# A change to a kernel

A Trainium2 kernel in raw Bass. Each change is traced through the code before it is run; then its result is given, and at the end why.

## The inputs

From the reference program:

~~~python
kernel_name = 'mk_hybrid_d2_jaxref_r8_c460b9'
~~~

The reference program's inputs, by name, type and shape:

~~~text
L0_attn_a_x: float32 [1, 2048, 256]
L0_attn_a_Wq: float32 [256, 256]
L0_attn_a_Wk: float32 [256, 256]
L0_attn_a_Wv: float32 [256, 256]
L0_attn_a_Wo: float32 [256, 256]
L0_attn_b_Wq: float32 [256, 256]
L0_attn_b_Wk: float32 [256, 256]
L0_attn_b_Wv: float32 [256, 256]
L0_attn_b_Wo: float32 [256, 256]
L0_ffn_w_gate: float32 [1024, 256]
L0_ffn_w_up: float32 [1024, 256]
L0_ffn_w_down: float32 [256, 1024]
L1_attn_a_W_attn: float32 [256, 768]
L1_attn_a_W_proj: float32 [256, 256]
L1_attn_a_lambda_q1: float32 [256]
L1_attn_a_lambda_k1: float32 [256]
L1_attn_a_lambda_q2: float32 [256]
L1_attn_a_lambda_k2: float32 [256]
L1_attn_b_Wkv: float32 [256, 64]
L1_attn_b_Wkup: float32 [64, 256]
L1_attn_b_Wvup: float32 [64, 256]
L1_attn_b_Wq: float32 [256, 256]
L1_attn_b_Wqr: float32 [256, 64]
L1_attn_b_Wkr: float32 [64, 64]
L1_attn_b_Wo: float32 [256, 256]
L1_ffn_weight: float32 [256, 256]
L1_ffn_scale: float32 [256]
~~~

## The kernel

This version passes the check below. Parts that the changes do not touch are left out, as marked.

~~~python
from contextlib import ExitStack
import numpy as np
import concourse.bass as bass
from concourse import mybir
F32 = mybir.dt.float32
F32R = mybir.dt.float32r
BF16 = mybir.dt.bfloat16
I32 = mybir.dt.int32
ALU = mybir.AluOpType
ACT = mybir.ActivationFunctionType
AX = mybir.AxisListType
P = 128
T, D, HID = 2048, 256, 1024
H, DH = 16, 16
NB = T // P
CH = 512
NC = T // CH
BPC = CH // P
KD = D // P
HG = 4
NG = H // HG
NP = HG // 2
VW = DH + 1
HALF = 64
SROWS = 3 * DH
KROWS = SROWS + 2
ROPE = 64
LATENT = 64
LN_EPS = 1e-5
EPS = 1e-7
LOWEST = -3.0e38
LAMBDA_INIT = 0.2
DIFF_SCALE = (D // H // 2) ** -0.5
MAX_NORM = 0.99
LAG = 2
SETS = 3
PAIRS = 2
SLOTS = 3
AR_RING = 5
STACK_STEP = 5
SLACK = 9.0
VALUES_FIRST = 2
REST_ORDER = (0, 1, 2, 3, 4, 5, 6, 7)
RESTS_FIRST = 2
REST_STEP = 2
class Count:
    def __init__(self, base=0):
        self.base, self.k = base, 0
    def next(self):
        self.k += 1
        return self.base + self.k
class Layer:
    def __init__(self, name, causal, zeros, rope, sem):
        self.name, self.causal, self.zeros, self.rope = name, causal, zeros, rope
        self.units, self.chunk_first, self.chunk_last = [], [], []
# ... lines 56 to 63 left out
        self.jobs = []
# ... lines 65 to 73 left out
        self.tiles = [(tb, i, s0, w) for g, p, tb, i, s0, w, _ in self.jobs if p == 0 and g == 0] if rope else []
# ... lines 75 to 79 left out
        self.stack_in = s("stack_in")
# ... lines 81 to 97 left out
    def place(self):
        n, self.slot_at, self.taken = 0, {}, []
        for step in self.steps:
            if step[0] in TAKES:
                self.slot_at[step] = [((n + i) % SLOTS, (n + i) // SLOTS + 1) for i in range(TAKES[step[0]])]
                n += TAKES[step[0]]
            self.taken.append([(i, (n - i + SLOTS - 1) // SLOTS) for i in range(SLOTS) if n > i])
    def diagonal(self, u):
        _, c, sb, off = self.units[u]
        return self.causal and sb >= BPC * c
    def plan(self):
        width = lambda u: (CH - self.units[u][3]) / CH
        ones, done_at, turned = [], [], None
        values = [] if self.causal else [(0.0, ("val", n)) for n in range(NB // 2)]
        ones, values = values[:VALUES_FIRST], values[VALUES_FIRST:]
        for n, (g, p, tb, i, s0, w, diag) in enumerate(self.jobs):
            if n and n % 2 == 0 and values:
# ... lines 115 to 126 left out
        done_at.append(sum(x[0] for x in ones))
# ... lines 128 to 130 left out
        def two(cost, *step):
            nonlocal run
            twos.append((cost, step))
            run += cost
# ... lines 135 to 149 left out
        def target(x):
            for (x0, y0), (x1, y1) in zip(hull, hull[1:]):
                if x <= x1:
                    return y0 + (y1 - y0) * (x - x0) / (x1 - x0)
            return total
# ... lines 155 to 184 left out
TAKES = {"max": 2, "mtr": 1, "otr": 1, "rope": 1, "rest": 1}
def build(nc, a, out):
    nc.disable_value_cache = True
    ctx = ExitStack()
    with ctx:
        def sb(name, shape, dt=F32):
            return ctx.enter_context(nc.sbuf_tensor(name, shape, dt))
        def sem(name):
            return ctx.enter_context(nc.semaphore(name))
        def sb_at(name, shape, dt, offset):
            return nc.alloc_sbuf_tensor_at(name, shape, dt, offset=offset)
        def next_offset():
            return (nc.sbuf_base + 31) // 32 * 32
        X = sb("X", [P, NB, D])
        HT = sb("HT", [P, NC, KD, CH])
        ON = HT[:].rearrange("p c k t -> p (c k t)").rearrange("p (b d) -> p b d", d=D)
        VO = sb("VO", [P, NB * H * VW + 2 * DH - VW])
        VALL = VO[:, 0:NB * H * VW].rearrange("p (b h d) -> p b h d", h=H, d=VW)
        VALUES = VALL[:, :, :, 0:DH]
        v_tile = lambda b, h: VO[:, (b * H + h) * VW:(b * H + h) * VW + 2 * DH]
        q_at = next_offset()
        QR = sb("QR", [P, 2 * NP * T], F32R)
        QF = sb_at("QF", [P, 2 * NP * T], F32, q_at)
        k_at = next_offset()
        KR = sb("KR", [P, 2 * NP * T], F32R)
        KF = sb_at("KF", [P, 2 * NP * T], F32, k_at)
        PF = sb("PF", [P, SETS * HG * CH])
        PT = PF[:].rearrange("p (u j t) -> p u j t", u=SETS, j=HG)
        wa_at = next_offset()
        WA = sb("WA", [P, 6144])
        RQ = sb_at("RQ", [P, 2, T], F32R, wa_at)
        wb_at = next_offset()
        WB = sb("WB", [P, 4096])
        RK = sb_at("RK", [P, 2, T], F32R, wb_at)
        WC = sb("WC", [P, 3072])
        MASK = sb("MASK", [P, CH], BF16)
        JUNK = sb("JUNK", [P, BPC * D], BF16)
        OS = sb("OS", [P, CH])
        IDF = sb("IDF", [P, P])
        ONE = sb("ONE", [P, 1])
        CNT = sb("CNT", [P, NB])
        CNTI = sb("CNTI", [P, NB], I32)
        ZLAST = sb("ZLAST", [P, 1])
        MP = sb("MP", [P, NC + 1, NC, 2 * NP * BPC])
        MX = sb("MX", [P, NC, 2 * NP * BPC])
        MRH = sb("MRH", [2 * NP * BPC, P], F32R)
        MRL = sb("MRL", [2 * NP * BPC, P], F32R)
        EM = sb("EM", [P, 2, BPC, HG])
        TV = sb("TV", [P, 2, BPC, HG, DH])
        TZ = sb("TZ", [P, 2, BPC, HG])
        RZ = sb("RZ", [P, BPC, HG])
        ST = sb("ST", [P, BPC, 6])
        MV = sb("MV", [P, BPC, 2])
        NW = sb("NW", [P, 8, BPC])
        LAM = sb("LAM", [P, 8])
        QSC = sb("QSC", [P, 1])
        SEL = sb("SEL", [P, 2])
        PS = ctx.enter_context(nc.psum_tensor("PS", [P, 8 * CH], F32))
        bank = lambda b, n=CH, o=0: PS[:, b * CH + o:b * CH + o + n]
        GT = QF[:, 0:4096].rearrange("p (m t) -> p m t", t=CH)
        LNH = QF[:, 4096:6144].rearrange("p (x b d) -> p x b d", x=2, d=D)
        OT = QF[:, 6144:8192].rearrange("p (x k t) -> p x k t", x=2, k=KD)
        TH = PF[:, 0:1024].rearrange("p (x t) -> p x t", x=2)
        TA = PF[:, 1024:2048].rearrange("p (x t) -> p x t", x=2)
        Y2 = PF[:, 2048:3072].rearrange("p (b d) -> p b d", d=D)
        CUM = PF[:, 2048:4096].rearrange("p (x k t) -> p x k t", x=2, k=KD)
        CKV = PF[0:LATENT, 3072:4096].rearrange("p (x t) -> p x t", x=2)
        VH = PF[:, 4096:5120].rearrange("p (k t) -> p k t", k=KD)
        VS = PF[:, 5120:6144].rearrange("p (x t) -> p x t", x=2)
        STG = PF[:, 4096:6144].rearrange("p (x i t) -> p x i t", x=2, i=2)
        UNDER = QF[:, 2 * NP * T // 2:2 * NP * T]
        FS = UNDER[:, 0:(NB - 1) * D].rearrange("p (b d) -> p b d", d=D)
        TRI = UNDER[:, (NB - 1) * D:(NB - 1) * D + P]
        ONES = UNDER[:, (NB - 1) * D + P:NB * D]
        VREST = [WC[:, BPC * D * c:BPC * D * (c + 1)].rearrange("p (b d) -> p b d", d=D) for c in range(NC - 1)]
        VREST.append(WB[:, 0:BPC * D].rearrange("p (b d) -> p b d", d=D))
        COS = KF[0:ROPE, 4096:4096 + T]
        SIN = KF[0:ROPE, 4096 + T:4096 + 2 * T]
        RA = WA[0:ROPE, 5120:6144].rearrange("p (x t) -> p x t", x=2)
        WGT = WA[:, 0:2048].rearrange("p (k m) -> p k m", k=KD)
        WUT = WA[:, 2048:4096].rearrange("p (k m) -> p k m", k=KD)
        WDT = WA[:, 4096:6144].rearrange("p (m d) -> p m d", d=D)
        sq = lambda w, o: w[:, o:o + KD * D].rearrange("p (k n) -> p k n", k=KD)
        W0 = {x: sq(WB, 512 * i) for i, x in enumerate(("q", "k", "v", "o"))}
        WL = {x: sq(WB, 2048 + 512 * i) for i, x in enumerate(("q", "k", "v", "o"))}
        WAT = WB[:, 0:1536].rearrange("p (k n) -> p k n", k=KD)
        W1A = {"q": sq(WB, 1536), "k": sq(WB, 2048), "v": WAT[:, :, 2 * D:3 * D], "o": sq(WA, 4096)}
        W2 = {"q": sq(WC, 0), "o": sq(WC, 512)}
        WN = sq(WC, 1024)
        SCALE = WC[:, 1536:1792]
        WKV = WC[:, 1792:1920].rearrange("p (k n) -> p k n", k=KD)
        WQR = [WC[:, 1920 + 128 * i:2048 + 128 * i].rearrange("p (k n) -> p k n", k=KD) for i in range(2)]
        WKR = [WC[0:LATENT, 2176 + 64 * i:2240 + 64 * i] for i in range(2)]
        WKUP = WC[0:LATENT, 2304:2560]
        WVUP = WC[0:LATENT, 2560:2816]
        AR = [WA[:, 4096 + CH * n:4096 + CH * (n + 1)] for n in range(4)] + [WC[:, 1792:2304]]
        NAT = {"gate": QF[:, 0:2048].rearrange("p (m d) -> p m d", d=D),
               "up": QF[:, 2048:4096].rearrange("p (m d) -> p m d", d=D),
               "down": QF[:, 6144:8192].rearrange("p (r m) -> p r m", r=KD)}
        NATL = {x: PF[:, 2048 + 512 * i:2048 + 512 * (i + 1)].rearrange("p (e d) -> p e d", e=KD) for i, x in enumerate(("q", "k", "v", "o"))}
        LV = WC[:, 2048:3072].rearrange("p (i d) -> p i d", d=D)
        L0 = Layer("a", True, True, False, sem)
        L1 = Layer("b", False, False, False, sem)
        L2 = Layer("c", True, False, True, sem)
        scr = {(L.name, w): nc.dram_tensor(f"parts_{L.name}_{w}", (2, D, T), F32, kind="Internal").ap()
               for L in (L0, L1, L2) for w in "qk"}
        scr_ar = nc.dram_tensor("rope_scores", (NB, P, T), F32, kind="Internal").ap()
        scr_r = {w: nc.dram_tensor(f"rope_parts_{w}", (2, ROPE, T), F32, kind="Internal").ap() for w in "qk"}
# ... lines 293 to 302 left out
        d_ready, d_free = sem("d_ready"), sem("d_free")
        a_ready, a_free = sem("a_ready"), sem("a_free")
# ... lines 305 to 307 left out
        high_ready = sem("high_ready")
# ... lines 309 to 313 left out
        parts_out = [sem("parts_out0"), sem("parts_out1")]
# ... lines 315 to 324 left out
        att = {"A": L0, "B": L1, "C": L2}
        def each(*kinds):
            return [(k, c) for k in kinds for c in range(NC)]
        def wave(*kinds):
            return [(kinds[i], c) for t in range(2 * len(kinds) + NC) for i in range(len(kinds)) for c in [t - 2 * i] if 0 <= c < NC]
        start = wave("in", "p0")
        start.insert(start.index(("p0", 0)) + 1, ("wt", 0))
        start.append(("rest", 0))
        PROGRAM = [("in", start), ("A", None), ("", wave("o0", "ffn", "lin", "ffn") + each("p1", "v1")), ("B", None),
                   ("", wave("o1", "hyp", "p2")), ("C", None), ("", wave("o2", "hypout"))]
        HAS_NORM = {"in", "o0", "ffn", "lin", "o1", "hyp", "o2"}
        OUTW = {"o0": W0["o"], "o1": W1A["o"], "o2": W2["o"], "lin": WL["o"]}
        PROJ = {"p0": (L0, W0, T ** -0.5), "p1": (L1, W1A, None), "p2": (L2, W2, (DH + ROPE) ** -0.5)}
        N_TRANSPOSED = 16
        BANKS = {"in": (0, 0), "wt": (0, N_TRANSPOSED), "rest": (0, 0), "p0": (4, 2), "p1": (4, 0), "v1": (0, 2), "p2": (8, 3), "o0": (2, 2), "o1": (2, 2), "o2": (2, 2),
                 "ffn": (18, 0), "lin": (6, 2), "hyp": (2, 0), "hypout": (2, 0)}
        D_COUNT, A_COUNT, HT_AT = {}, {}, []
        NORM_OF = {}
        d_total, a_total = 0, 0
        for kind, steps in PROGRAM:
# ... lines 345 to 365 left out
        L_KEY = {"a": "A", "b": "B", "c": "C"}
        block = ctx.enter_context(nc.Block())
        STACK_DMAS = 16 * 12
        ROW_DMAS = 16 * 8
        ROPE_DMAS = 16 * 8
        PARTS_ORDER = [("q", 0), ("q", 1), ("k", 0), ("k", 1)]
        N_CONST = 7
        ROPE_PARTS = ((0, 0), (0, 1), (1, 0))
        passed = {n: sem(f"passed_{n}") for n in ("sp", "pool", "dve")}
        def settled(name, engine):
            engine.sem_inc(passed[name], 1)
        @block.sync
        def _(sp):
# ... lines 379 to 389 left out
            for i, x in enumerate(("lq1", "lk1", "lq2", "lk2")):
                sp.dma_start(LV[:, i, :], a[x].partition_broadcast(P)).then_inc(lam_in, 16)
            sp.dma_start(SEL[:], a["rows"]).then_inc(lam_in, 16)
            parts, rope_parts = Count(), Count()
            parts_at = {}
            def project(kind, c, d0):
                L = PROJ[kind][0]
                t = slice(c * CH, (c + 1) * CH)
                tiles = [(scr[L.name, w][:, e * P:(e + 1) * P, t], P) for w, e in PARTS_ORDER]
                if L.rope:
                    tiles += [(scr_r[w][:, :, t], ROPE) for w in "qk"]
                for i, (dst, rows) in enumerate(tiles):
                    if i == 0 and c > 0:
                        parts_in_dram(L, c - 1)
                    n = parts.next() - 1
                    if rows == P:
                        sp.wait_ge(d_free, d0 + i + 1)
                    else:
                        sp.wait_ge(rope_split, rope_parts.next())
                    sp.dma_start(dst.rearrange("i f t -> f i t"), STG[0:rows, n % 2, :, :]).then_inc(parts_out[n % 2], 16)
                    if (kind, c, i) == ("p0", 1, 0):
                        sp.wait_ge(a_free, wt_done)
                        sp.wait_ge(const_ready, N_CONST)
                    if c > 0:
                        load_chunk(L, c - 1, range(3 * i // len(tiles), 3 * (i + 1) // len(tiles)))
                        if L.rope and i < 4:
                            load_rope(L, c - 1, range(i, i + 1))
                parts_at[L.name, c] = parts.k
            def load_stacks(L, group, parity, t=slice(0, T), pieces=range(3)):
                for n in pieces:
                    for dst, w, i in ((QR, "q", (0, 0, 1)[n]), (KR, "k", (0, 1, 0)[n])):
                        x = scr[L.name, w][i, bass.ds(group * (HG * DH), HG * DH), t].rearrange("(q h d) t -> h d q t", q=NP, h=2)
                        for h in range(2):
                            rows = slice(HALF * h + n * DH, HALF * h + (n + 1) * DH)
                            y = dst[rows, bass.ds(parity * (NP * T), NP * T)].bitcast(F32)
                            sp.dma_start(y.rearrange("d (q t) -> d q t", q=NP)[:, :, t], x[h]).then_inc(L.stack_in, 16)
            def parts_in_dram(L, c):
                for i in range(2):
                    sp.wait_ge(parts_out[i], 16 * ((parts_at[L.name, c] + 1 - i) // 2))
            def load_chunk(L, c, pieces=range(3)):
                if c > 0 and len(pieces) and pieces[0] == 0:
                    sp.wait_ge(L.stack_in, c * STACK_DMAS)
                load_stacks(L, 0, 0, slice(c * CH, (c + 1) * CH), pieces)
            def max_rows(L, parity, c, slot, uses):
                sp.wait_ge(L.slot_free[slot], uses)
                settled("sp", sp)
                for i, src in enumerate((MRH, MRL)):
                    for x in range(2 * NP):
                        h, q = x // NP, x % NP
                        row = HALF * h + SROWS + i
                        dst = QR[row:row + 1, bass.ds(parity * (NP * T) + (q * T + c * CH), CH)].bitcast(F32)
                        sp.dma_start(dst.rearrange("o (b t) -> o b t", t=P), src[x * BPC:(x + 1) * BPC, :].bitcast(F32))\
                            .then_inc(L.max_rows_in, 16)
            def ar_load(L, n):
                tb, i, s0, w = L.tiles[n % len(L.tiles)]
                sp.dma_start(AR[n % AR_RING][:, 0:w], scr_ar[tb, :, s0:s0 + w]).then_inc(ar_in[n % AR_RING], 16)
            def attention_steps(L):
                n_tiles = NG * len(L.tiles)
# ... lines 448 to 454 left out
                for at, step in enumerate(L.steps):
# ... lines 456 to 467 left out
                    if step[0] == "rope":
                        n = step[1]
                        tb, i, s0, w = L.tiles[n]
                        sp.wait_ge(ar_made, n + 1)
                        sp.dma_start(scr_ar[tb, :, s0:s0 + w], AR[n % AR_RING][:, 0:w]).then_inc(ar_out[n % AR_RING], 16)
                    if step[0] == "pv" and step[1] in stacks:
                        g, i = stacks[step[1]]
                        if i == 0:
                            if g > 1:
                                sp.wait_ge(L.pv_done, (g - 1) * L.n_group)
                            elif L.zeros:
                                for n in REST_ORDER:
                                    slot, uses = L.slot_at["rest", n][0]
                                    sp.wait_ge(L.slot_free[slot], uses)
                            sp.wait_ge(L.stack_in, (g - 1 + NC) * STACK_DMAS)
                            settled("sp", sp)
                        load_stacks(L, g, g & 1, pieces=range(i, i + 1))
            def load_rope(L, c, pieces=range(4)):
                if c > 0 and pieces[0] == 0:
                    sp.wait_ge(L.rope_in, c * ROPE_DMAS)
                t = slice(c * CH, (c + 1) * CH)
                for n in pieces:
                    dst, w, i = ((RQ, "q", 0), (RK, "k", 0), (RQ, "q", 1), (RK, "k", 1))[n]
                    for h in range(2):
                        sp.dma_start(dst[HALF * h:HALF * (h + 1), i, t].bitcast(F32), scr_r[w][i, :, t]).then_inc(L.rope_in, 16)
            def attention(L):
                parts_in_dram(L, NC - 1)
                if L.rope:
                    load_rope(L, NC - 1)
                load_chunk(L, NC - 1)
                if L.name == "b":
                    sp.wait_ge(d_free, D_COUNT["B"])
                    sp.dma_start(W1A["o"], km(a["proj"])).then_inc(wo1_in, 16)
                if L.rope:
                    half = NP * T
                    sp.dma_start(KR[SROWS:KROWS, half:2 * half].bitcast(F32), KR[SROWS:KROWS, 0:half].bitcast(F32)).then_inc(L.ones_in, 16)
                attention_steps(L)
            for kind, steps in PROGRAM:
# ... lines 506 to 522 left out
                for k, c, d0, a0 in steps:
# ... lines 524 to 526 left out
                    if (k, c) == ("p2", 0):
                        sp.wait_ge(L1.pv_done, L1.n_unit)
                        sp.dma_start(COS, a["cos"]).then_inc(rope_tab_in, 16)
                        sp.dma_start(SIN, a["sin"]).then_inc(rope_tab_in, 16)
                    if k in PROJ:
# ... lines 532 to 538 left out
        def _(pool):
            g_ = nc.gpsimd
            order = Count()
            def link(ins):
                ins.then_inc(gp, 1)
                pool.wait_ge(gp, order.next())
            consts = Count()
            def constant(ins):
                ins.then_inc(const_ready, 1)
                pool.wait_ge(const_ready, consts.next())
            link(g_.memset(IDF[:], 0.0))
            constant(g_.affine_select(out=IDF[:], in_=IDF[:], compare_op=ALU.not_equal, fill=1.0, base=0,
# ... lines 551 to 563 left out
            def suffixes():
                pool.wait_ge(a_free, rest_a0)
                link(g_.memset(TRI, 1.0))
                link(g_.affine_select(out=TRI, in_=TRI, compare_op=ALU.is_gt, fill=0.0, base=0,
                                      pattern=[[-1, P]], channel_multiplier=1))
                link(g_.memset(ONES, 1.0))
                sums = FS.rearrange("p b (h d) -> p b h d", d=DH)
                g_.tensor_copy(sums[:, NB - 2], VALUES[:, NB - 1]).then_inc(fs_ready, 1)
                for n, b in enumerate(range(NB - 3, -1, -1)):
                    pool.wait_ge(fs_ready, n + 1)
                    g_.tensor_tensor(sums[:, b], sums[:, b + 1], VALUES[:, b + 1], ALU.add).then_inc(fs_ready, 1)
# ... lines 575 to 598 left out
            for kind, steps in PROGRAM:
                if steps is None:
                    L = att[kind]
# ... lines 602 to 619 left out
        def _(pe):
            mm = nc.tensor.matmul
            nd, na = Count(), Count()
            def d_bank():
                n = nd.next() - 1
                if n >= 4:
                    pe.wait_ge(d_free, n - 3)
                return n % 4
            def a_bank():
                n = na.next() - 1
                if n >= 4:
                    pe.wait_ge(a_free, n - 3)
                return 4 + n % 4
            def over_k(dst, left, right, n=KD):
                for k in range(n):
                    ins = mm(dst, left(k), right(k), start=k == 0, stop=k == n - 1)
                return ins
            def rope_product(dst, h, left, l0, m, right, r0, n, r, start=True):
                rows = slice(HALF * h, HALF * (h + 1))
                i, k = ROPE_PARTS[r]
                return mm(dst, left[rows, i, l0:l0 + m], right[rows, k, r0:r0 + n], start=start and r == 0, stop=r == len(ROPE_PARTS) - 1)
# ... lines 641 to 659 left out
            def norm_transposes(n):
                pe.wait_ge(norm_ready, n + 1)
                for k in range(KD):
                    b = a_bank()
                    for i in range(BPC):
                        ins = nc.tensor.transpose(bank(b, P, i * P), LNH[:, n % 2, i, k * P:(k + 1) * P], IDF[:])
                    ins.then_inc(a_ready, 1)
            def token_major(left, right, n_k, ring, ready, wide=2):
                for h in range(BPC // 2):
                    b = ring()
                    for i in range(2):
                        ins = over_k(bank(b, D, i * D), lambda k: left(k, 2 * h + i), right, n_k)
                    ins.then_inc(ready, 1)
            def main(k, c, d0, a0):
# ... lines 674 to 680 left out
                if k not in ("o0", "o1", "o2"):
                    pe.wait_ge(a_free, HT_AT[norm_of[c]])
                if k in ("p0", "p1"):
                    L, W, _ = PROJ[k]
# ... lines 685 to 688 left out
                    for w, e in PARTS_ORDER:
# ... lines 690 to 693 left out
                if k == "p2":
                    L, W, _ = PROJ[k]
# ... lines 696 to 698 left out
                    for e in range(KD):
                        b = d_bank()
                        over_k(bank(b), lambda kk: W["q"][:, kk, e * P:(e + 1) * P], ht).then_inc(d_ready, 1)
                    pe.wait_ge(a_free, latent_done)
                    for e in range(KD):
                        b = d_bank()
# ... lines 705 to 742 left out
            def rest_product(x, n):
                for i in range(2):
                    b = 2 * n + i
                    dst = bank(x, D, i * D)
                    if b < NB - 1:
                        pe.wait_ge(fs_ready, NB - 1 - b)
                        mm(dst, ONES, FS[:, b], start=True, stop=False)
                    ins = mm(dst, TRI, VALUES[:, b], start=b == NB - 1, stop=True)
                return ins
            def max_pair(L, n, slots):
                g, p, tb, i, s0, w, diag = L.jobs[n]
                t0 = (g % 2 * NP + p) * T
                for h in range(2):
                    rows = slice(HALF * h, HALF * h + SROWS)
                    slot, uses = slots[h]
                    if uses > 1:
                        pe.wait_ge(L.slot_free[slot], uses - 1)
                    mm(bank(slot, w), QR[rows, t0 + tb * P:t0 + (tb + 1) * P], KR[rows, t0 + s0:t0 + s0 + w],
                       start=True, stop=True).then_inc(L.slot_ready[slot], 1)
            def attention(L):
                pe.wait_ge(d_free, D_COUNT[L_KEY[L.name]])
                pe.wait_ge(a_free, {"a": rest_a0, "b": v1_a0, "c": A_COUNT["C"]}[L.name])
                pe.wait_ge(const_ready, N_CONST)
                for step in L.steps:
                    if step in L.slot_at:
                        slots = L.slot_at[step]
                        slot, uses = slots[0]
                        if step[0] != "max" and uses > 1:
                            pe.wait_ge(L.slot_free[slot], uses - 1)
                    if step[0] == "rest":
                        rest_product(slot, step[1]).then_inc(L.slot_ready[slot], 1)
                    if step[0] == "rope":
                        tb, i, s0, w = L.tiles[step[1]]
                        if tb % BPC == 0 and i == 0:
                            pe.wait_ge(L.rope_in, (tb // BPC + 1) * ROPE_DMAS)
                        for part in range(len(ROPE_PARTS)):
                            ins = rope_product(bank(slot, w), step[1] % 2, RQ, tb * P, P, RK, s0, w, part)
                        ins.then_inc(L.slot_ready[slot], 1)
                    if step[0] == "max":
                        job = step[1]
                        g, _, tb, i = L.jobs[job][:4]
                        if (g, tb, L.jobs[job][1]) == (0, 0, 0) and not L.causal:
                            pe.wait_ge(L.stack_in, (i + 1) * STACK_DMAS)
                        if g > 0 and tb == 0 and i == 0 and L.jobs[job][1] == 0:
                            pe.wait_ge(L.stack_in, (NC + g) * STACK_DMAS)
                        if g == 0 and tb % BPC == 0 and i == 0 and L.jobs[job][1] == 0:
                            pe.wait_ge(L.stack_in, (tb // BPC + 1 if L.causal or tb == 0 else NC) * STACK_DMAS)
# ... lines 790 to 805 left out
                    if step[0] == "score":
# ... lines 807 to 811 left out
                        if not L.causal and (u, q) == (0, 0):
                            pe.wait_ge(a_free, A_COUNT["B"])
# ... lines 814 to 870 left out
        def _(act):
# ... lines 872 to 874 left out
            def take(dst, src_of, scale=1.0, rows=P):
                n = na.next() - 1
                act.wait_ge(a_ready, n + 1)
                src = src_of(4 + n % 4)
                if scale == 1.0:
                    return sc.copy(dst, src)
                return sc.mul(dst, src, scale)
            def weight_copies():
                for w in (WGT, WUT):
                    for k in range(KD):
                        for m in range(2):
                            take(w[:, k, m * CH:(m + 1) * CH], bank).then_inc(a_free, 1)
                for m in range(4):
                    take(WDT[:, 2 * m:2 * m + 2, :], lambda b: bank(b).rearrange("p (m d) -> p m d", d=D)).then_inc(a_free, 1)
                for w in ("q", "k", "v", "o"):
                    take(WL[w], lambda b: bank(b).rearrange("p (k e) -> p k e", k=KD)).then_inc(a_free, 1)
            def main(k, c, d0, a0):
                if k == "wt":
                    weight_copies()
                if k == "lin":
                    for e in range(KD):
                        n = c_v.next()
                        if n > 2:
                            act.wait_ge(v_used, n - 2)
                        take(VS[:, n % 2, :], bank).then_inc(a_free, 1)
                if k in ("o0", "o1", "o2"):
                    for kk in range(KD):
                        take(OT[:, c % 2, kk, :], bank, 1.0 - LAMBDA_INIT if k == "o1" else 1.0).then_inc(a_free, 1)
                if k == "p2":
                    take(CKV[:, c % 2, :], lambda b: bank(b)[0:LATENT]).then_inc(a_free, 1)
                if k == "rest":
                    act.wait_ge(lam_dots, 1)
                    sc.activation(LAM[:, 2:4], LAM[:, 4:6], ACT.Exp).then_inc(lam_exp, 1)
                if k in ("p0", "p1", "p2"):
                    L, W, scale = PROJ[k]
                    for i, (w, e) in enumerate(PARTS_ORDER):
                        if (w, scale, c, e) == ("q", None, 0, 0):
                            act.wait_ge(lam_done, 1)
                        factor = 1.0 if w == "k" else QSC[:] if scale is None else float(scale)
                        n = parts.next() - 1
                        if n >= 2:
                            act.wait_ge(parts_out[n % 2], 16 * (n // 2))
                        act.wait_ge(d_ready, d0 + i + 1)
                        sc.activation(STG[:, n % 2, 0, :].bitcast(F32R), bank((d0 + i) % 4), ACT.Copy, scale=factor).then_inc(high_ready, 1)
                    if L.rope:
                        for _ in "qk":
                            n = parts.next() - 1
                            act.wait_ge(parts_out[n % 2], 16 * (n // 2))
                            act.wait_ge(rope_ready, rope_parts.next())
                            sc.copy(STG[0:ROPE, n % 2, 0, :].bitcast(F32R), TH[0:ROPE, n % 2, :]).then_inc(high_ready, 1)
                    if (k, c) == ("p0", 0):
                        act.wait_ge(const_ready, N_CONST)
                    for h in range(0 if k == "p1" else 2):
                        b0 = BPC * c + 2 * h
                        take(VALUES[:, b0:b0 + 2].rearrange("p b h d -> p (b h) d"),
                             lambda b: bank(b).rearrange("p (x d) -> p x d", d=DH)).then_inc(a_free, 1)
                if k == "ffn":
                    for m in range(HID // P):
                        n = c_tanh.next()
                        act.wait_ge(d_ready, d0 + 2 * m + 1)
                        if n > 2:
                            act.wait_ge(d_free, gates[n - 3])
                        gates.append(d0 + 2 * m + 1)
                        sc.activation(TH[:, n % 2, :], bank((d0 + 2 * m) % 4), ACT.Tanh, scale=0.5).then_inc(tanh_ready, 1)
                if k in ("hyp", "hypout"):
                    act.wait_ge(n2_ready, c_n2.next())
                    sc.activation(NW[:, 5, :], NW[:, 4, :], ACT.Tanh).then_inc(n2_tanh, 1)
            parts, rope_parts = Count(), Count()
            def norm_copies(c):
                for k in range(KD):
                    take(HT[:, c, k, :], bank).then_inc(a_free, 1)
            gates = []
            for kind, steps in PROGRAM:
                if steps is None:
                    L = att[kind]
# ... lines 950 to 992 left out
        def _(dve):
# ... lines 994 to 997 left out
            def link(*ins):
                for i in ins:
                    i.then_inc(vc, 1)
                    order.k += 1
                dve.wait_ge(vc, order.k)
            def bank_in():
                n = nd.next() - 1
                dve.wait_ge(d_ready, n + 1)
                return n % 4
            def rsqrt(dst, src, tmp):
                link(v.tensor_scalar(dst.bitcast(I32), src.bitcast(I32), 1, None, ALU.logical_shift_right))
                link(v.tensor_scalar(dst.bitcast(I32), dst.bitcast(I32), -1.0, float(0x5F3759DF), ALU.mult, ALU.add))
                for _ in range(3):
                    link(v.scalar_tensor_tensor(out=tmp, in0=dst, scalar=-0.5, in1=src, op0=ALU.mult, op1=ALU.mult))
                    link(v.tensor_tensor(tmp, tmp, dst, ALU.mult))
                    link(v.scalar_tensor_tensor(out=dst, in0=tmp, scalar=1.5, in1=dst, op0=ALU.add, op1=ALU.mult))
            norms = Count()
            def norm(c):
                n = norms.next() - 1
                link(*[v.bn_stats(ST[:, i, :], X[:, BPC * c + i, :]) for i in range(BPC)])
                link(*[v.bn_aggr(MV[:, i, :], ST[:, i, :]) for i in range(BPC)])
                link(v.tensor_scalar(NW[:, 0, :], MV[:, :, 1], LN_EPS, None, ALU.add))
                rsqrt(NW[:, 1, :], NW[:, 0, :], NW[:, 2, :])
                if n >= 2:
                    dve.wait_ge(a_free, HT_AT[n - 2])
                for i in range(BPC):
                    ins = v.tensor_scalar(LNH[:, n % 2, i, :], X[:, BPC * c + i, :], MV[:, i, 0:1], NW[:, 1, i:i + 1],
                                          ALU.subtract, ALU.mult)
                ins.then_inc(norm_ready, 1)
            def residual(c):
                for h in range(2):
                    b = bank_in()
                    x = X[:, BPC * c + 2 * h:BPC * c + 2 * h + 2, :]
                    ins = v.tensor_tensor(x, bank(b).rearrange("p (b d) -> p b d", d=D), x, ALU.add)
                    ins.then_inc(d_free, 1)
                    order_x(ins)
            def order_x(ins):
                dve.wait_ge(d_free, nd.k)
            def low_part(rows, n, src, factor):
                dve.wait_ge(high_ready, n + 1)
                return v.scalar_tensor_tensor(out=STG[0:rows, n % 2, 1, :].bitcast(F32R), in0=src, scalar=factor,
                                              in1=STG[0:rows, n % 2, 0, :], op0=ALU.mult, op1=ALU.subtract)
            def main(k, c, d0, a0):
                if k in PROJ:
                    L, W, scale = PROJ[k]
                    for w, e in PARTS_ORDER:
                        b = bank_in()
                        factor = 1.0 if w == "k" else QSC[:] if scale is None else float(scale)
                        low_part(P, c_parts.next() - 1, bank(b), factor).then_inc(d_free, 1)
                    if L.rope:
                        if c == 0:
                            dve.wait_ge(rope_tab_in, 32)
                        t = slice(c * CH, (c + 1) * CH)
                        for w in "qk":
                            s = float(scale) if w == "q" else 1.0
                            n = c_parts.next() - 1
                            for i, tab in enumerate((COS, SIN)):
                                b = bank_in()
                                v.scalar_tensor_tensor(out=RA[:, i, :], in0=bank(b)[0:ROPE], scalar=s, in1=tab[:, t],
                                                       op0=ALU.mult, op1=ALU.mult).then_inc(d_free, 1)
                            dve.wait_ge(d_free, nd.k)
                            if c_ropes.k >= 2:
                                dve.wait_ge(rope_split, c_ropes.k - 1)
# ... lines 1061 to 1133 left out
                def clink(ins):
                    ins.then_inc(L.chain, 1)
                    dve.wait_ge(L.chain, chain.next())
# ... lines 1137 to 1216 left out
            def lambdas():
                dve.wait_ge(lam_in, 16 * 5)
                link(*[v.tensor_tensor_reduce(out=JUNK[:, i * D:(i + 1) * D], in0=LV[:, 2 * i, :], in1=LV[:, 2 * i + 1, :], scale=1.0, scalar=0.0,
                                              op0=ALU.mult, op1=ALU.add, accum_out=LAM[:, i:i + 1]) for i in range(2)])
                v.tensor_copy(LAM[:, 4:6], LAM[:, 0:2]).then_inc(lam_dots, 1)
                dve.wait_ge(lam_exp, 1)
                link(v.tensor_tensor(LAM[:, 6:7], LAM[:, 2:3], LAM[:, 3:4], ALU.subtract))
                link(v.tensor_scalar(LAM[:, 6:7], LAM[:, 6:7], LAMBDA_INIT, -DIFF_SCALE, ALU.add, ALU.mult))
                link(v.tensor_scalar(LAM[:, 7:8], SEL[:, 0:1], DIFF_SCALE, None, ALU.mult))
                v.scalar_tensor_tensor(out=QSC[:], in0=SEL[:, 1:2], scalar=LAM[:, 6:7], in1=LAM[:, 7:8], op0=ALU.mult,
                                       op1=ALU.add).then_inc(lam_done, 1)
            def attention(L):
                link(v.memset(MP[:], LOWEST))
                if L.zeros:
                    link(v.memset(MP[:, NC], 0.0))
                    link(v.tensor_copy(MP[:, NC, NC - 1, BPC - 1::BPC], ZLAST[:].to_broadcast([P, 2 * NP])))
                if L.rope:
                    dve.wait_ge(a_free, A_COUNT[L_KEY[L.name]])
                attention_steps(L)
# ... lines 1236 to 1250 left out
_NAMES = {"x": "L0_attn_a_x", "L0a_q": "L0_attn_a_Wq", "L0a_k": "L0_attn_a_Wk", "L0a_v": "L0_attn_a_Wv", "L0a_o": "L0_attn_a_Wo",
# ... lines 1252 to 1257 left out
def _shape_constants():
    inv = (1.0 / np.power(np.float32(10000.0), np.arange(0, ROPE, 2, dtype=np.float32) / np.float32(ROPE))).astype(np.float32)
    angle = np.outer(inv, np.arange(T, dtype=np.float32)).astype(np.float32)
    cos, sin = np.cos(angle).astype(np.float32), np.sin(angle).astype(np.float32)
    first = (np.arange(P) % DH < DH // 2).astype(np.float32)
    return {"cos": np.concatenate([cos, cos]), "sin": np.concatenate([-sin, sin]), "rows": np.stack([first, 1 - first], 1)}
def kernel(**inputs):
    import concourse.bacc as bacc
    from concourse.bass_utils import run_bass_kernel_spmd
    nc = bacc.Bacc("TRN2", target_bir_lowering=False, num_devices=1)
    given = {k: np.ascontiguousarray(inputs[n]) for k, n in _NAMES.items()}
    given.update(_shape_constants())
    arrays = {f"in_{k}": np.ascontiguousarray(x) for k, x in given.items()}
    aps = {k: nc.dram_tensor(f"in_{k}", x.shape, mybir.dt.from_np(x.dtype), kind="ExternalInput").ap() for k, x in given.items()}
    out = nc.dram_tensor("out_0", (1, T, D), F32, kind="ExternalOutput").ap()
    build(nc, aps, out)
    return run_bass_kernel_spmd(nc, [arrays], core_ids=[0]).results[0]["out_0"]
~~~

## The check

Each version is built for the chip and then run in the instruction-level simulator with its race detector on. The run must end, and the outputs must be finite and agree with the reference within bounds. A version can fail by a data race, a semaphore race, a deadlock, NaN or inf, wrong values, a read of memory that it has not written, or a refusal by the build. The simulator fills memory that was never written with NaN and refuses most reads of bytes that still belong to an earlier tile.

## Change 1, to the kernel above

~~~diff
--- before.py
+++ after.py
@@ -39,7 +39,7 @@
 AR_RING = 5
 STACK_STEP = 5
 SLACK = 9.0
-VALUES_FIRST = 2
+VALUE_STEP = 4
 REST_ORDER = (0, 1, 2, 3, 4, 5, 6, 7)
 RESTS_FIRST = 2
 REST_STEP = 2
@@ -109,9 +109,8 @@
         width = lambda u: (CH - self.units[u][3]) / CH
         ones, done_at, turned = [], [], None
         values = [] if self.causal else [(0.0, ("val", n)) for n in range(NB // 2)]
-        ones, values = values[:VALUES_FIRST], values[VALUES_FIRST:]
         for n, (g, p, tb, i, s0, w, diag) in enumerate(self.jobs):
-            if n and n % 2 == 0 and values:
+            if n % VALUE_STEP == VALUE_STEP - 1 and values:
                 ones.append(values.pop(0))
             if self.rope and g == 0 and p == 0:
                 ones.append((1.0 * w / CH + 0.3, ("rope", n // NP)))
@@ -251,7 +250,7 @@
         CKV = PF[0:LATENT, 3072:4096].rearrange("p (x t) -> p x t", x=2)
         VH = PF[:, 4096:5120].rearrange("p (k t) -> p k t", k=KD)
         VS = PF[:, 5120:6144].rearrange("p (x t) -> p x t", x=2)
-        STG = PF[:, 4096:6144].rearrange("p (x i t) -> p x i t", x=2, i=2)
+        STG = [PF[:, o:o + 2 * CH].rearrange("p (i t) -> p i t", i=2) for o in (4096, 5120, 2048, 3072)]
         UNDER = QF[:, 2 * NP * T // 2:2 * NP * T]
         FS = UNDER[:, 0:(NB - 1) * D].rearrange("p (b d) -> p b d", d=D)
         TRI = UNDER[:, (NB - 1) * D:(NB - 1) * D + P]
@@ -311,7 +310,9 @@
         fs_ready = sem("fs_ready")
         zero_last = sem("zero_last")
         wo1_in = sem("wo1_in")
-        parts_out = [sem("parts_out0"), sem("parts_out1")]
+        parts_out = [sem(f"parts_out{i}") for i in range(len(STG))]
+        k_in = [sem(f"b_k_in{c}") for c in range(NC)]
+        q_in = [sem(f"b_q_in{c}") for c in range(NC)]
         n2_ready, n2_tanh = sem("n2_ready"), sem("n2_tanh")
         lam_dots, lam_exp, lam_done = sem("lam_dots"), sem("lam_exp"), sem("lam_done")
         perm_done = sem("perm_done")
@@ -330,7 +331,9 @@
         start = wave("in", "p0")
         start.insert(start.index(("p0", 0)) + 1, ("wt", 0))
         start.append(("rest", 0))
-        PROGRAM = [("in", start), ("A", None), ("", wave("o0", "ffn", "lin", "ffn") + each("p1", "v1")), ("B", None),
+        middle = wave("o0", "ffn", "lin", "ffn")
+        middle = middle[:-1] + [("p1", 0), ("p1", 1)] + middle[-1:] + [("p1", 2), ("p1", 3)] + each("v1")
+        PROGRAM = [("in", start), ("A", None), ("", middle), ("B", None),
                    ("", wave("o1", "hyp", "p2")), ("C", None), ("", wave("o2", "hypout"))]
         HAS_NORM = {"in", "o0", "ffn", "lin", "o1", "hyp", "o2"}
         OUTW = {"o0": W0["o"], "o1": W1A["o"], "o2": W2["o"], "lin": WL["o"]}
@@ -368,7 +371,14 @@
         STACK_DMAS = 16 * 12
         ROW_DMAS = 16 * 8
         ROPE_DMAS = 16 * 8
-        PARTS_ORDER = [("q", 0), ("q", 1), ("k", 0), ("k", 1)]
+        PARTS_ORDER = {"p0": [("q", 0), ("q", 1), ("k", 0), ("k", 1)], "p1": [("k", 0), ("q", 0), ("k", 1), ("q", 1)]}
+        PARTS_ORDER["p2"] = PARTS_ORDER["p0"]
+        STACK_IN = {"a": NC, "b": 0, "c": NC}
+        part_at, part_uses = [], [0] * len(STG)
+        for k, each_chunk, ring in (("p0", 4, 2), ("p1", 4, 4), ("p2", 6, 2)):
+            for n in range(NC * each_chunk):
+                part_at.append((n % ring, part_uses[n % ring]))
+                part_uses[n % ring] += 1
         N_CONST = 7
         ROPE_PARTS = ((0, 0), (0, 1), (1, 0))
         passed = {n: sem(f"passed_{n}") for n in ("sp", "pool", "dve")}
@@ -392,10 +402,33 @@
             sp.dma_start(SEL[:], a["rows"]).then_inc(lam_in, 16)
             parts, rope_parts = Count(), Count()
             parts_at = {}
+            def store(n, dst, rows):
+                i, _ = part_at[n]
+                sp.dma_start(dst.rearrange("i f t -> f i t"), STG[i][0:rows]).then_inc(parts_out[i], 16)
+            def stored(n):
+                i, uses = part_at[n]
+                sp.wait_ge(parts_out[i], 16 * (uses + 1))
+            def project_b(c, d0):
+                t = slice(c * CH, (c + 1) * CH)
+                for i, (w, e) in enumerate(PARTS_ORDER["p1"]):
+                    n = parts.next() - 1
+                    parts_b[c, w, e] = n
+                    sp.wait_ge(d_free, d0 + i + 1)
+                    store(n, scr["b", w][:, e * P:(e + 1) * P, t], P)
+                    if (c, i) == (2, 0):
+                        load_b("q", 0)
+                    if (c, i) == (NC - 1, 2):
+                        load_b("k", c)
+                if c < NC - 1:
+                    load_b("k", c)
+            def load_b(w, c):
+                stored(parts_b[c, w, 0])
+                load_stacks(L1, 0, 0, slice(c * CH, (c + 1) * CH), range(3), (w,), {"q": q_in, "k": k_in}[w][c])
+            parts_b = {}
             def project(kind, c, d0):
                 L = PROJ[kind][0]
                 t = slice(c * CH, (c + 1) * CH)
-                tiles = [(scr[L.name, w][:, e * P:(e + 1) * P, t], P) for w, e in PARTS_ORDER]
+                tiles = [(scr[L.name, w][:, e * P:(e + 1) * P, t], P) for w, e in PARTS_ORDER[kind]]
                 if L.rope:
                     tiles += [(scr_r[w][:, :, t], ROPE) for w in "qk"]
                 for i, (dst, rows) in enumerate(tiles):
@@ -406,7 +439,7 @@
                         sp.wait_ge(d_free, d0 + i + 1)
                     else:
                         sp.wait_ge(rope_split, rope_parts.next())
-                    sp.dma_start(dst.rearrange("i f t -> f i t"), STG[0:rows, n % 2, :, :]).then_inc(parts_out[n % 2], 16)
+                    store(n, dst, rows)
                     if (kind, c, i) == ("p0", 1, 0):
                         sp.wait_ge(a_free, wt_done)
                         sp.wait_ge(const_ready, N_CONST)
@@ -415,17 +448,19 @@
                         if L.rope and i < 4:
                             load_rope(L, c - 1, range(i, i + 1))
                 parts_at[L.name, c] = parts.k
-            def load_stacks(L, group, parity, t=slice(0, T), pieces=range(3)):
+            def load_stacks(L, group, parity, t=slice(0, T), pieces=range(3), which="qk", landed=None):
                 for n in pieces:
                     for dst, w, i in ((QR, "q", (0, 0, 1)[n]), (KR, "k", (0, 1, 0)[n])):
+                        if w not in which:
+                            continue
                         x = scr[L.name, w][i, bass.ds(group * (HG * DH), HG * DH), t].rearrange("(q h d) t -> h d q t", q=NP, h=2)
                         for h in range(2):
                             rows = slice(HALF * h + n * DH, HALF * h + (n + 1) * DH)
                             y = dst[rows, bass.ds(parity * (NP * T), NP * T)].bitcast(F32)
-                            sp.dma_start(y.rearrange("d (q t) -> d q t", q=NP)[:, :, t], x[h]).then_inc(L.stack_in, 16)
+                            sp.dma_start(y.rearrange("d (q t) -> d q t", q=NP)[:, :, t], x[h]).then_inc(landed or L.stack_in, 16)
             def parts_in_dram(L, c):
-                for i in range(2):
-                    sp.wait_ge(parts_out[i], 16 * ((parts_at[L.name, c] + 1 - i) // 2))
+                for n in (parts_at[L.name, c] - 2, parts_at[L.name, c] - 1):
+                    stored(n)
             def load_chunk(L, c, pieces=range(3)):
                 if c > 0 and len(pieces) and pieces[0] == 0:
                     sp.wait_ge(L.stack_in, c * STACK_DMAS)
@@ -479,7 +514,8 @@
                                 for n in REST_ORDER:
                                     slot, uses = L.slot_at["rest", n][0]
                                     sp.wait_ge(L.slot_free[slot], uses)
-                            sp.wait_ge(L.stack_in, (g - 1 + NC) * STACK_DMAS)
+                            if g - 1 + STACK_IN[L.name]:
+                                sp.wait_ge(L.stack_in, (g - 1 + STACK_IN[L.name]) * STACK_DMAS)
                             settled("sp", sp)
                         load_stacks(L, g, g & 1, pieces=range(i, i + 1))
             def load_rope(L, c, pieces=range(4)):
@@ -491,10 +527,16 @@
                     for h in range(2):
                         sp.dma_start(dst[HALF * h:HALF * (h + 1), i, t].bitcast(F32), scr_r[w][i, :, t]).then_inc(L.rope_in, 16)
             def attention(L):
-                parts_in_dram(L, NC - 1)
-                if L.rope:
-                    load_rope(L, NC - 1)
-                load_chunk(L, NC - 1)
+                if L.name == "b":
+                    for c in range(1, NC):
+                        load_b("q", c)
+                    for w, e in PARTS_ORDER["p1"]:
+                        stored(parts_b[NC - 1, w, e])
+                else:
+                    parts_in_dram(L, NC - 1)
+                    if L.rope:
+                        load_rope(L, NC - 1)
+                    load_chunk(L, NC - 1)
                 if L.name == "b":
                     sp.wait_ge(d_free, D_COUNT["B"])
                     sp.dma_start(W1A["o"], km(a["proj"])).then_inc(wo1_in, 16)
@@ -528,7 +570,9 @@
                         sp.wait_ge(L1.pv_done, L1.n_unit)
                         sp.dma_start(COS, a["cos"]).then_inc(rope_tab_in, 16)
                         sp.dma_start(SIN, a["sin"]).then_inc(rope_tab_in, 16)
-                    if k in PROJ:
+                    if k == "p1":
+                        project_b(c, d0)
+                    elif k in PROJ:
                         project(k, c, d0)
                     if k == "hypout":
                         sp.wait_ge(x_done, c + 1)
@@ -686,7 +730,7 @@
                         pe.wait_ge(w0_in, 16 * 4)
                     if (k, c) == ("p1", 0):
                         pe.wait_ge(perm_done, 4 * KD)
-                    for w, e in PARTS_ORDER:
+                    for w, e in PARTS_ORDER[k]:
                         b = d_bank()
                         over_k(bank(b), lambda kk: W[w][:, kk, e * P:(e + 1) * P], ht).then_inc(d_ready, 1)
                     if k == "p0":
@@ -760,9 +804,10 @@
                     mm(bank(slot, w), QR[rows, t0 + tb * P:t0 + (tb + 1) * P], KR[rows, t0 + s0:t0 + s0 + w],
                        start=True, stop=True).then_inc(L.slot_ready[slot], 1)
             def attention(L):
-                pe.wait_ge(d_free, D_COUNT[L_KEY[L.name]])
-                pe.wait_ge(a_free, {"a": rest_a0, "b": v1_a0, "c": A_COUNT["C"]}[L.name])
                 pe.wait_ge(const_ready, N_CONST)
+                d_last = D_COUNT[L_KEY[L.name]] - 1
+                for slot in range(SLOTS):
+                    pe.wait_ge(d_free, d_last - (d_last - slot) % 4 + 1)
                 for step in L.steps:
                     if step in L.slot_at:
                         slots = L.slot_at[step]
@@ -781,12 +826,15 @@
                     if step[0] == "max":
                         job = step[1]
                         g, _, tb, i = L.jobs[job][:4]
-                        if (g, tb, L.jobs[job][1]) == (0, 0, 0) and not L.causal:
-                            pe.wait_ge(L.stack_in, (i + 1) * STACK_DMAS)
+                        if L.name == "b" and g == 0 and tb % BPC == 0 and L.jobs[job][1] == 0:
+                            if i == 0:
+                                pe.wait_ge(q_in[tb // BPC], STACK_DMAS // 2)
+                            if tb == 0:
+                                pe.wait_ge(k_in[i], STACK_DMAS // 2)
                         if g > 0 and tb == 0 and i == 0 and L.jobs[job][1] == 0:
-                            pe.wait_ge(L.stack_in, (NC + g) * STACK_DMAS)
-                        if g == 0 and tb % BPC == 0 and i == 0 and L.jobs[job][1] == 0:
-                            pe.wait_ge(L.stack_in, (tb // BPC + 1 if L.causal or tb == 0 else NC) * STACK_DMAS)
+                            pe.wait_ge(L.stack_in, (STACK_IN[L.name] + g) * STACK_DMAS)
+                        if L.name != "b" and g == 0 and tb % BPC == 0 and i == 0 and L.jobs[job][1] == 0:
+                            pe.wait_ge(L.stack_in, (tb // BPC + 1) * STACK_DMAS)
                         max_pair(L, job, slots)
                     if step[0] == "val":
                         c, h = divmod(step[1], BPC // 2)
@@ -809,8 +857,9 @@
                         t0 = (g % 2 * NP + q) * T
                         if u in L.chunk_first and q == 0:
                             pe.wait_ge(L.max_rows_in, (g * NC + c + 1) * ROW_DMAS)
-                        if not L.causal and (u, q) == (0, 0):
-                            pe.wait_ge(a_free, A_COUNT["B"])
+                        if (u, q) == (0, 0):
+                            pe.wait_ge(d_free, D_COUNT[L_KEY[L.name]])
+                            pe.wait_ge(a_free, A_COUNT[L_KEY[L.name]])
                         if L.rope and (u, q) == (L.n_group, 0):
                             pe.wait_ge(L.ones_in, 16)
                         n = NP * u + q
@@ -907,21 +956,22 @@
                     sc.activation(LAM[:, 2:4], LAM[:, 4:6], ACT.Exp).then_inc(lam_exp, 1)
                 if k in ("p0", "p1", "p2"):
                     L, W, scale = PROJ[k]
-                    for i, (w, e) in enumerate(PARTS_ORDER):
+                    for i, (w, e) in enumerate(PARTS_ORDER[k]):
                         if (w, scale, c, e) == ("q", None, 0, 0):
                             act.wait_ge(lam_done, 1)
                         factor = 1.0 if w == "k" else QSC[:] if scale is None else float(scale)
-                        n = parts.next() - 1
-                        if n >= 2:
-                            act.wait_ge(parts_out[n % 2], 16 * (n // 2))
+                        x, uses = part_at[parts.next() - 1]
+                        if uses:
+                            act.wait_ge(parts_out[x], 16 * uses)
                         act.wait_ge(d_ready, d0 + i + 1)
-                        sc.activation(STG[:, n % 2, 0, :].bitcast(F32R), bank((d0 + i) % 4), ACT.Copy, scale=factor).then_inc(high_ready, 1)
+                        sc.activation(STG[x][:, 0, :].bitcast(F32R), bank((d0 + i) % 4), ACT.Copy, scale=factor).then_inc(high_ready, 1)
                     if L.rope:
                         for _ in "qk":
                             n = parts.next() - 1
-                            act.wait_ge(parts_out[n % 2], 16 * (n // 2))
+                            x, uses = part_at[n]
+                            act.wait_ge(parts_out[x], 16 * uses)
                             act.wait_ge(rope_ready, rope_parts.next())
-                            sc.copy(STG[0:ROPE, n % 2, 0, :].bitcast(F32R), TH[0:ROPE, n % 2, :]).then_inc(high_ready, 1)
+                            sc.copy(STG[x][0:ROPE, 0, :].bitcast(F32R), TH[0:ROPE, n % 2, :]).then_inc(high_ready, 1)
                     if (k, c) == ("p0", 0):
                         act.wait_ge(const_ready, N_CONST)
                     for h in range(0 if k == "p1" else 2):
@@ -1035,12 +1085,13 @@
                 dve.wait_ge(d_free, nd.k)
             def low_part(rows, n, src, factor):
                 dve.wait_ge(high_ready, n + 1)
-                return v.scalar_tensor_tensor(out=STG[0:rows, n % 2, 1, :].bitcast(F32R), in0=src, scalar=factor,
-                                              in1=STG[0:rows, n % 2, 0, :], op0=ALU.mult, op1=ALU.subtract)
+                stg = STG[part_at[n][0]]
+                return v.scalar_tensor_tensor(out=stg[0:rows, 1, :].bitcast(F32R), in0=src, scalar=factor,
+                                              in1=stg[0:rows, 0, :], op0=ALU.mult, op1=ALU.subtract)
             def main(k, c, d0, a0):
                 if k in PROJ:
                     L, W, scale = PROJ[k]
-                    for w, e in PARTS_ORDER:
+                    for w, e in PARTS_ORDER[k]:
                         b = bank_in()
                         factor = 1.0 if w == "k" else QSC[:] if scale is None else float(scale)
                         low_part(P, c_parts.next() - 1, bank(b), factor).then_inc(d_free, 1)
~~~

### Trace

1. Hunks in order.
 - `VALUE_STEP = 4` replaces `VALUES_FIRST`; `plan` places the eight `val` steps of layer b by job index.
 - `STG` becomes four views of PF at 4096, 5120, 2048, 3072; `parts_out` grows to 4; new `k_in`, `q_in` (4 each).
 - `middle` puts `("p1",0)`, `("p1",1)` ahead of the last `ffn`, the other two after it, then `v1`.
 - `PARTS_ORDER` is keyed by kind; `part_at` maps part index to (slot, earlier uses); `STACK_IN` is 0 for b.
 - SP: `store`, `stored`, `project_b`, `load_b`; `load_stacks` gains `which`, `landed`; `attention` has its own b branch.
 - PE: per-slot `d_free` waits; the full `d_free`/`a_free` waits move to the first score; the max waits change.
 - ACT and DVE index STG through `part_at`.

2. Part slots. p0 has 16 parts on ring 2: slots 0 and 1 get uses 0..7. p1 is n=16..31 on ring 4: slots 0,1 get uses 8..11, slots 2,3 get 0..3. p2 is n=32..55 on ring 2: uses 12..23. ACT waits `parts_out[x] >= 16 * uses` before refilling. At n=16 that is 128 = 8 stores, which p0 made. At n=32 it is 192 = 12 stores. Four p1 parts per chunk means each slot always carries the same (w, e). TH still uses `n % 2`; n=36 is even and has slot 0, so TH and STG stay paired. Counts agree.

3. Can two stores in flight fill one another's count on `parts_out`? The Trainium skill's DMA page warns that shared semaphores mix early engine completions. Here ACT rewrites a slot only after its previous store reached its full count, and SP stores it only after DVE's `d_free` (for the rope parts `rope_split`), which follows `high_ready`. At most one store per semaphore is in flight, so `stored(parts_b[0,"q",0])`, called when chunk 1 has already been stored, is still met only by the intended full count.

4. First writes of slots 2 and 3 (PF 2048:4096). `uses` is 0, so ACT waits only on `d_ready`. The earlier users are CUM, NATL and layer A's PT; Y2 and CKV share these bytes but come later. The wave has t=7: lin 3, ffn 1; t=8: ffn 2; t=9: ffn 3, so both p1 chunks come after lin 3. PE starts and completes matmuls in order, so a p1 `d_ready` follows PE's lin 3 products. If CUM is read to make VH, the lin 3 product already depends on that read. The lin code is left out. The remaining ffn 3 uses TH and TA at PF 0:2048 by name, disjoint from the four slots.

5. Does p1 0 overwrite weights or HT needed by ffn 3? It writes none: PE only reads HT chunk c and W1A. W1A["k"] at WB 2048 aliases WL["q"], and W1A["q"] aliases W0["o"]; their permutation is guarded by `pe.wait_ge(perm_done, 4 * KD)`, with the Pool side left out. lin and o0 are complete in program order before p1 0, so the aliasing itself needs nothing from ffn 3. Where the permutation sits in Pool's order is not printed.

6. HT readiness. `pe.wait_ge(a_free, HT_AT[norm_of[c]])` stays. p1 0 and 1 need the norms of ffn 0 and 1, earlier than ffn 2; p1 2 and 3 follow ffn 3. The position of `norm_transposes` and the calculation of HT_AT are left out; both are driven by PROGRAM.

7. Early KR loads. `load_b("k", 0)` runs after p1 0, writing chunk 0's columns within KR 0:4096, rows 0..47 of each half. No printed middle-phase view lies in KF 0:4096 (COS and SIN start at 4096). Layer A's reads of KR by PE precede p1 on PE, and SP reaches the load through `d_free`. Clear.

8. Early QR load. QR 0:4096 is GT, which ffn 3 still uses. `load_b("q", 0)` is at `(c, i) == (2, 0)`, after `sp.wait_ge(d_free, d0 + i + 1)` for p1 2. DVE increments that after ffn 3's residual, which needs PE's down product and so its GT reads. The load cannot overtake ffn 3. LNH and OT lie above 4096, outside it.

9. DRAM order. Group 0 takes features 0:64, wholly inside e=0, so `stored(parts_b[c, w, 0])` is enough. k for c=3 loads at i=2, after its store at i=0. Later groups need e=1 too: attention b waits `stored` for all four parts of chunk 3, and step 2's slot pairing makes that cover earlier chunks.

10. Stack counts. One of q or k has 3 pieces × 2 halves = 6 DMAs = 96 = `STACK_DMAS // 2`. At tb=0, PE waits q_in[0] and k_in[i] for i=0..3; at tb=4, 8, 12 the next q_in. In b, `stack_in` begins at zero: group 1 brings 192, and PE waits (0+1)*192. For g=2 SP waits 192, for g=3 384. For g=1 the wait is skipped: nothing has been put on `stack_in` yet, and group 1 goes to the other parity half. Each target is the exact total issued so far, so no different increment can serve.

11. `val` steps against the moved waits. The first score waits `a_free >= A_COUNT["B"]`, needing every val first. They now enter before jobs 3, 7, ..., 31. `("rope", n // NP)` under p == 0 shows p innermost, so query chunk 0 has 4 tb × 4 i × 2 p = 32 jobs, n=0..31. Val 7 precedes job 31, the last max of chunk 0; the score needs that chunk's max rows. HT is also read by val and aliased by ON, but ON output comes after scores. The merge of ones and twos is left out, but the data dependence agrees with this order.

12. PE attention start. Max uses banks 0..2. With, for example, d_last % 4 = 3, the waits are for d_last-2, d_last-1, d_last as counts, exactly the last use of each bank; the fourth bank waits until the score. Is `rest_a0` needed by layer a? `rest_product` first waits `fs_ready` for its even b (b=14 for n=7), and Pool's `suffixes` waits `a_free, rest_a0` before any fs_ready. VALUES 15 is covered. Layer c's max and rope depend on `stack_in` and `rope_in`; its value reads come after the first score.

13. PT covers all of PF. ACT's exponentials into PT need scores, scores need `max_rows_in`, and SP issues those after waiting for all last p1 stores. No overlap with a staging read remains.

14. QSC. k comes first in p1, with factor 1.0. ACT waits `lam_done` at (q, e=0), i=1, and DVE's `low_part` waits `high_ready` for that part. Ordered. The operands keep dtype, partitions and memory, so build legality is unchanged.

15. Semaphores grow by 10; the full count is left out, against the 256 on the core, of which some are reserved. No SBUF is added.

16. Weighing: no printed line gives a race, a short count or a cycle. The riskiest new access is the QR load over GT, closed by `sp.wait_ge(d_free, d0 + i + 1)` at p1 2. Residual risk is Pool's permutation position and the unseen readers of PF 2048:4096. A pass is forecast.

Verdict before the run: it passes the check (chance of passing: 75 in 100).

### Result

The version passed the check. It also gave the right result on a Trainium2 chip.

## Why change 1 passed

A near version deadlocked:

~~~text
DeadlockException: Deadlock detected!
simulate(): machine quiescent with 59 timeline(s) still parked — deadlock:
  core 0 I-19653: parked on SemWait { wait: SyncWait { sync_type: semaphore, id: 137, ant_name: Some("b_score_ready"), wait_mode: sem_ge_imm, wait_value: Some(2), wait_reg: None }, receive_overhead_ns: 8 }
  core 0 I-2316: parked on SemWait { wait: SyncWait { sync_type: semaphore, id: 160, ant_name: Some("c_exp_done"), wait_mode: sem_ge_imm, wait_value: Some(1), wait_reg: None }, receive_overhead_ns: 8 }
[cut]
~~~

From that version to this one:

~~~diff
--- before.py
+++ after.py
@@ -40,5 +40,5 @@
 STACK_STEP = 5
 SLACK = 9.0
-VALUE_STEP = 6
+VALUE_STEP = 4
 REST_ORDER = (0, 1, 2, 3, 4, 5, 6, 7)
 RESTS_FIRST = 2
~~~

The place that could most easily have broken is the first score of layer b. PE waits there on `pe.wait_ge(a_free, A_COUNT[L_KEY[L.name]])`, and the `val` steps that lead to those increments are on PE's own list. PE runs that list in order, so every `val` must stand ahead of `("score", 0, 0)`. That rule comes from the code.

With `VALUE_STEP = 4`, `n % VALUE_STEP == VALUE_STEP - 1` places the eight vals before jobs 3, 7, 11, 15, 19, 23, 27 and 31. Chunk 0 has 4 × 4 × 2 = 32 jobs, 0 to 31. The first score needs that chunk's max rows through `L.max_rows_in`, so it follows job 31 and all eight vals.

With 6, the vals stand before jobs 5, 11, 17, 23, 29, 35, 41 and 47: three come after chunk 0. A first score placed between them makes PE wait for vals behind it. The message fits: I-19653 is parked on `b_score_ready` at 2, likely ACT waiting for unit 0's scores, and I-2316 on `c_exp_done`, a wait of the next layer. The message does not show PE's own wait, and the merge in `plan` is left out.

The kernel before the change put two vals first and the other six before jobs 2 to 12.

The trace in hindsight. Step 11 decided it: it recounted 32 jobs, put val 7 before job 31 and tied this to the score's wait on `a_free`. Recounts agree: part uses 0 to 7, 8 to 11 and 12 to 23; stack targets 192 and 384; half counts of 96; ten new semaphores.

Step 16 named the load over GT as the riskiest access, while the near version shows that a later place of the last `val` deadlocks; with `VALUE_STEP = 4` it stands before job 31, the last job of chunk 0. Steps 4, 5, 6, 11 and 15 rested partly on left-out lines. The pass settles, for the simulator's runs, the doubts about Pool's permutation and the readers of PF 2048:4096; the right result on the chip agrees.

To carry over. When work that feeds a count is spread through an in-order engine's step list, count the trip at which its last item is placed and check that it precedes that engine's own wait on the full count; here the 32 jobs of chunk 0 were a bound sure to be safe, and the exact place of the first score is in the left-out merge.
